# A change to a kernel

A Trainium2 kernel in Tile for eight cores. Each change is traced through the code before it is run; then its result is given, and at the end why.

## The inputs

From the reference program:

~~~python
kernel_name = 'mk_adj_preln_d2_adj_512_a20f2c'
~~~

The reference program's inputs, by name, type and shape, before any split over the cores:

~~~text
x: bfloat16 [4096, 512]
adj: bfloat16 [4096, 4096]
L0_gnn_W_Q: bfloat16 [512, 512]
L0_gnn_W_K: bfloat16 [512, 512]
L0_gnn_W_V: bfloat16 [512, 512]
L1_gnn_kernels: bfloat16 [8, 512, 64]
L1_gnn_attn_self: bfloat16 [8, 64]
L1_gnn_attn_neigh: bfloat16 [8, 64]
L1_gnn_biases: bfloat16 [8, 64]
~~~

## The kernel

This version passes the check below.

~~~python
import math
import concourse.bass as bass
import concourse.tile as tile
from concourse import mybir
from concourse.masks import make_identity
F32 = mybir.dt.float32
BF = mybir.dt.bfloat16
AF = mybir.ActivationFunctionType
OP = mybir.AluOpType
AX = mybir.AxisListType
PSUM = bass.MemoryType.PSUM
N, D, H, F = 4096, 512, 8, 64
R = 512
NT = 4
MT = 32
W65 = F + 1
FE = H * W65
PW = FE + 128
GROUPS = [list(range(8))]
LN_EPS = 1e-5
EPS = float(2.0**-52)
C_ERF = 2.0 / math.sqrt(math.pi)
def input_shard_spec():
    return {"x": (("core_a", "core_b", "hbm"), None), "adj": (("core_a", "core_b", "hbm"), None)}
def kernel(tc, ins, outs):
    nc = tc.nc
    x, adj = ins["x"], ins["adj"]
    wq, wk, wv = ins["L0_gnn_W_Q"], ins["L0_gnn_W_K"], ins["L0_gnn_W_V"]
    kern, a_self, a_neigh, bias = (
        ins["L1_gnn_kernels"], ins["L1_gnn_attn_self"], ins["L1_gnn_attn_neigh"], ins["L1_gnn_biases"],
    )
    out = outs[0]
    GATHER = "R p f -> S p R f"
    ENG = {mybir.EngineType.PE, mybir.EngineType.Activation, mybir.EngineType.DVE}
    PB = 8 * PW * 2
    HB = 24 * 1024
    EB = HB + 32 * 1024
    NB = EB + 16 * 1024
    GB = NB + 32 * 1024
    BANK = 2048
    with (
        tc.tile_pool(name="keep", bufs=1) as keep,
        tc.tile_pool(name="keep_a", bufs=1) as keep_a,
        tc.tile_pool(name="wk0", bufs=2) as wk0,
        tc.tile_pool(name="ps", bufs=1, space=PSUM) as ps,
        tc.manual_schedule(engines=ENG),
    ):
        xl = [keep.tile([128, D], BF, name=f"xl{t}") for t in range(NT)]
        for t in range(NT):
            (nc.sync, nc.scalar)[t % 2].dma_start(out=xl[t][:], in_=x[t * 128:(t + 1) * 128, :])
        identb = keep.tile([128, 128], BF, name="identb")
        identf = keep.tile([128, 128], F32, name="identf")
        eps_t = keep.tile([128, 1], F32, name="eps_t")
        mhalf = keep.tile([128, 1], F32, name="mhalf")
        nc.vector.memset(eps_t[:], LN_EPS)
        nc.vector.memset(mhalf[:], -0.5)
        make_identity(nc, identf[:])
        nc.vector.tensor_copy(identb[:], identf[:])
        wq_s = keep_a.tile([128, 4, D], BF, name="wq_s", offset=0)
        wk_s = keep_a.tile([128, 4, D], BF, name="wk_s", offset=4096)
        wkT = keep_a.tile([128, 4, D], BF, name="wkT", offset=8192)
        hqT = keep_a.tile([128, 4, R], BF, name="hqT", offset=12288)
        hTl = keep_a.tile([128, 4, 4, 128], BF, name="hTl", offset=16384)
        hl = keep_a.tile([128, 4, D], BF, name="hl", offset=20480)
        hTp = [keep_a.tile([128, 8, 4, 128], BF, name=f"hTp{c}", offset=HB + c * 8192) for c in range(NT)]
        hnp = [keep_a.tile([128, 8, D], BF, name=f"hnp{c}", offset=NB + c * 8192) for c in range(NT)]
        gT = keep_a.tile([128, 4, R], BF, name="gT", offset=GB)
        maskT = keep.tile([128, MT, R], BF, name="maskT")
        x2 = keep.tile([128, NT, D], F32, name="x2")
        pays = [keep.tile([128, PW], BF, name=f"pay{t}") for t in range(NT)]
        biasb = keep.tile([128, H * F], BF, name="biasb")
        idx = keep.tile([128, 1], F32, name="idx")
        idn = keep.tile([128, 1], F32, name="idn")
        hidx = keep.tile([128, H], F32, name="hidx")
        selS = keep.tile([128, H], F32, name="selS")
        selN = keep.tile([128, H], F32, name="selN")
        cS = keep.tile([128, 1], F32, name="cS")
        cN = keep.tile([128, 1], F32, name="cN")
        split = keep.tile([96, R], BF, name="split")
        kcat = keep.tile([128, 4, H, F], BF, name="kcat")
        w96 = keep.tile([128, 4, 96], F32, name="w96")
        wv_s = keep.tile([128, 4, D], BF, name="wv_s")
        def ln_scalars(src):
            st = wk0.tile([128, 6], F32, name="st", bufs=4)
            mv = wk0.tile([128, 2], F32, name="mv", bufs=4)
            rs = wk0.tile([128, 1], F32, name="rs", bufs=4)
            ve = wk0.tile([128, 1], F32, name="ve", bufs=4)
            nm = wk0.tile([128, 1], F32, name="nm", bufs=4)
            nc.vector.bn_stats(st[:], src)
            nc.vector.bn_aggr(mv[:], st[:])
            nc.gpsimd.tensor_tensor(ve[:], mv[:, 1:2], eps_t[:], op=OP.add)
            nc.gpsimd.tensor_tensor(rs[:], ve[:], mhalf[:], op=OP.pow)
            nc.gpsimd.tensor_scalar(nm[:], mv[:, 0:1], rs[:, 0:1], -1.0, op0=OP.mult, op1=OP.mult)
            return rs, nm
        def pt_tile():
            return ps.tile([128, 8, 128], BF, name="pt", bufs=2, offset=0)
        nc.sync.dma_start(out=wk_s[:], in_=wk[:, :].rearrange("(k p) d -> p k d", p=128))
        nc.sync.dma_start(out=wq_s[:], in_=wq[:, :].rearrange("(k p) d -> p k d", p=128))
        adjs = [wk0.tile([128, N], BF, name="adjt", bufs=2)]
        nc.sync.dma_start(out=adjs[0][:], in_=adj[0:128, :])
        lns = [ln_scalars(xl[t][:]) for t in range(NT)]
        for t in range(NT):
            rs, nm = lns[t]
            nc.scalar.activation(hl[:, t, :], xl[t][:], AF.Relu, bias=nm[:, 0:1], scale=rs[:, 0:1])
            pt = pt_tile()
            for k in range(4):
                nc.tensor.transpose(pt[:, k, :], hl[:, t, k * 128:(k + 1) * 128], identb[:])
            nc.vector.tensor_copy(hTl[:, t, :, :], pt[:, 0:4, :])
        with tc.collective(
            replica_groups=GROUPS, shared_outs=[a[:] for a in (*hTp, *hnp)], sems=8) as cc:
            for c in range(NT):
                cc.remote_dma_broadcast_einops(
                    hTp[c][:].rearrange("p r k n -> p r (k n)"), hTl[:, c, :, :].rearrange("p k n -> p (k n)"),
                    remote_sem=cc.sems[c], repeat=GATHER)
            for c in range(NT):
                cc.remote_dma_broadcast_einops(hnp[c][:], hl[:, c, :], remote_sem=cc.sems[4 + c], repeat=GATHER)
            for c in range(NT):
                cc.wait_inc(cc.sems[c], 16, acquire=[hTp[c][:]])
            for c in range(NT):
                cc.wait_inc(cc.sems[4 + c], 16, acquire=[hnp[c][:]])
        for d in range(4):
            pt = pt_tile()
            for i in range(4):
                nc.tensor.transpose(pt[:, i, :], wk_s[:, i, d * 128:(d + 1) * 128], identb[:])
            nc.scalar.copy(wkT[:, d, :], pt[:, 0:4, :].rearrange("p a b -> p (a b)"))
        def proj(w, src, dst):
            for d in range(4):
                pu = ps.tile([128, R], F32, name="pu", bufs=2, offset=2 * BANK)
                for k in range(4):
                    nc.tensor.matmul(pu[:], w[:, k, d * 128:(d + 1) * 128], src(k), start=k == 0, stop=k == 3)
                if d % 2 == 0:
                    nc.vector.tensor_copy(dst[:, d, :], pu[:])
                else:
                    last = nc.scalar.copy(dst[:, d, :], pu[:])
            return last
        gate = proj(wq_s, lambda k: hTl[:, :, k, :], hqT)
        proj(wkT, lambda k: hqT[:, k, :], gT)
        with tc.issue_after(gate.ins):
            adjs.append(wk0.tile([128, N], BF, name="adjt", bufs=2))
            nc.sync.dma_start(out=adjs[1][:], in_=adj[128:256, :])
            nc.sync.dma_start(out=wv_s[:], in_=wv[:, :].rearrange("(k p) d -> p k d", p=128))
            for k in range(4):
                nc.sync.dma_start(
                    out=kcat[:, k, :, :], in_=kern[:, k * 128:(k + 1) * 128, :].rearrange("h p f -> p h f"))
            att = keep_a.tile([128, 2, H * F], BF, name="att", offset=0)
            for i, a in enumerate((a_self, a_neigh)):
                nc.sync.dma_start(
                    out=att[:, i, :], in_=a[:, :].flatten().unsqueeze(0).to_broadcast([128, H * F]))
            nc.sync.dma_start(
                out=biasb[:], in_=bias[:, :].flatten().unsqueeze(0).to_broadcast([128, H * F]))
        def load_adj(t):
            adjs.append(wk0.tile([128, N], BF, name="adjt", bufs=2))
            nc.sync.dma_start(out=adjs[t][:], in_=adj[t * 128:(t + 1) * 128, :])
        def masks(t):
            av = adjs[t][:].rearrange("p (r c n) -> p c r n", r=8, c=NT)
            for c in range(4):
                pt = pt_tile()
                for r in range(8):
                    nc.tensor.transpose(pt[:, r, :], av[:, c, r, :], identb[:])
                nc.vector.tensor_scalar(
                    maskT[:, c * 8:(c + 1) * 8, t * 128:(t + 1) * 128], pt[:], 0.0, None, op0=OP.is_gt)
                yield
        def prep():
            nc.gpsimd.iota(
                idx[:], pattern=[[0, 1]], base=0, channel_multiplier=1, allow_small_or_imprecise_dtypes=True)
            nc.gpsimd.iota(
                hidx[:], pattern=[[1, H]], base=0, channel_multiplier=0, allow_small_or_imprecise_dtypes=True)
            for b in (32, 64):
                nc.vector.tensor_scalar(idx[b:b + 32, :], idx[b:b + 32, :], float(-b), None, op0=OP.add)
            nc.vector.tensor_scalar(idn[:], idx[:], -8.0, None, op0=OP.add)
            nc.vector.tensor_scalar(selS[:], hidx[:], idx[:, 0:1], None, op0=OP.is_equal)
            nc.vector.tensor_scalar(selN[:], hidx[:], idn[:, 0:1], None, op0=OP.is_equal)
            nc.vector.tensor_reduce(cS[:], selS[:], axis=AX.X, op=OP.add)
            nc.vector.tensor_reduce(cN[:], selN[:], axis=AX.X, op=OP.add, negate=True)
            nc.gpsimd.memset(w96[:], 0.0)
            for t in range(NT):
                nc.gpsimd.memset(pays[t][:, 0:FE], 1.0)
                nc.gpsimd.memset(pays[t][:, FE:], 0.0)
            yield
            for k in range(4):
                for i in range(2):
                    pr = keep_a.tile([128, H, F], F32, name="pr", offset=2048, bufs=2)
                    nc.gpsimd.tensor_tensor(
                        pr[:], kcat[:, k, :, :], att[:, i, :].rearrange("p (h f) -> p h f", f=F), op=OP.mult)
                    nc.vector.tensor_reduce(w96[:, k, i * 8:i * 8 + 8], pr[:], axis=AX.X, op=OP.add)
                nc.gpsimd.tensor_copy(w96[:, k, 32:48], w96[:, k, 0:16])
                nc.gpsimd.tensor_copy(w96[:, k, 64:80], w96[:, k, 0:16])
                yield
        scale = 1.0 / math.sqrt(D)
        st_ = {}
        def scores(t):
            sas = []
            mx = wk0.tile([128, 4], F32, name="mx")
            nmx = wk0.tile([128, 1], F32, name="nmx")
            sm = wk0.tile([128, 4], F32, name="sm")
            av = adjs[t][:].rearrange("p (r c n) -> p c r n", r=8, c=NT)
            st_[t] = (sas, nmx, sm, [])
            for c in range(4):
                pss = ps.tile([128, 8, 128], F32, name="pss", bufs=2, offset=4 * BANK)
                for hh in range(2):
                    for k in range(4):
                        nc.tensor.matmul(
                            pss[:, hh * 4:(hh + 1) * 4, :], gT[:, k, t * 128:(t + 1) * 128],
                            hTp[c][:, hh * 4:(hh + 1) * 4, k, :], start=k == 0, stop=k == 3)
                sa = keep_a.tile([128, 8, 128], F32, name="sa", bufs=4, offset=EB)
                sas.append(sa)
                nc.vector.tensor_tensor_reduce(
                    sa[:], pss[:], av[:, c, :, :], scale, -3.0e38, OP.mult, OP.max, mx[:, c:c + 1])
                if c == 3:
                    nc.vector.tensor_reduce(nmx[:], mx[:], axis=AX.X, op=OP.max, negate=True)
                yield
        def exp(t, c):
            sas, nmx, sm, p = st_[t]
            pc = wk0.tile([128, 8, 128], BF, name="p", bufs=4)
            p.append(pc)
            nc.scalar.activation(
                pc[:], sas[c][:], AF.Exp, bias=nmx[:, 0:1], scale=1.0, accum_out=sm[:, c:c + 1])
        def attend(t, nxt):
            p = st_[t][3]
            pu = ps.tile([128, D], F32, name="pU", offset=3 * BANK)
            st_[t] += (pu,)
            pTs = []
            def tr(c):
                pt = pt_tile()
                for r in range(8):
                    nc.tensor.transpose(pt[:, r, :], p[c][:, r, :], identb[:])
                pT = wk0.tile([128, 8, 128], BF, name="pT", bufs=3)
                nc.scalar.copy(pT[:], pt[:])
                pTs.append(pT)
            def mm(c):
                for r in range(8):
                    nc.tensor.matmul(
                        pu[:], pTs[c][:, r, :], hnp[c][:, r, :], start=c + r == 0, stop=c == 3 and r == 7)
            for c in range(5):
                if c < 4:
                    tr(c)
                    yield
                    if nxt is not None and c > 0:
                        exp(nxt, c - 1)
                if c > 0:
                    mm(c - 1)
                    yield
            if nxt is not None:
                exp(nxt, 3)
        def chain(t):
            sm, pu = st_[t][2], st_[t][4]
            rsm = wk0.tile([128, 1], F32, name="rsm")
            nc.vector.tensor_reduce(rsm[:], sm[:], axis=AX.X, op=OP.add)
            nc.vector.reciprocal(rsm[:], rsm[:])
            u = keep_a.tile([128, D], BF, name="u", offset=20736)
            nc.vector.tensor_scalar(u[:], pu[:], rsm[:, 0:1], None, op0=OP.mult)
            yield
            pt = pt_tile()
            for k in range(4):
                nc.tensor.transpose(pt[:, k, :], u[:, k * 128:(k + 1) * 128], identb[:])
            uT = keep_a.tile([128, 4, 128], BF, name="uT", offset=21760)
            nc.scalar.copy(uT[:], pt[:, 0:4, :])
            yield
            po = ps.tile([128, D], F32, name="po", offset=2 * BANK)
            for k in range(4):
                nc.tensor.matmul(po[:], uT[:, k, :], wv_s[:, k, :], start=k == 0, stop=k == 3)
            nc.vector.tensor_tensor(x2[:, t, :], po[:], xl[t][:], op=OP.add)
            rs, nm = ln_scalars(x2[:, t, :])
            yield
            h2 = wk0.tile([128, D], F32, name="h2", bufs=1)
            nc.scalar.activation(h2[:], x2[:, t, :], AF.Relu, bias=nm[:, 0:1], scale=rs[:, 0:1])
            yield
            ptf = ps.tile([128, 4, 128], F32, name="ptf", offset=2 * BANK)
            for k in range(4):
                nc.tensor.transpose(ptf[:, k, :], h2[:, k * 128:(k + 1) * 128], identf[:])
            h2Tf = wk0.tile([128, 4, 128], F32, name="h2Tf", bufs=1)
            h2Tb = keep_a.tile([128, 4, 128], BF, name="h2Tb", offset=22784)
            nc.vector.tensor_copy(h2Tf[:], ptf[:])
            nc.scalar.copy(h2Tb[:], h2Tf[:])
            yield
            pa = ps.tile([96, 128], F32, name="pt", bufs=2, offset=0)
            for k in range(4):
                nc.tensor.matmul(pa[:], w96[:, k, :], h2Tf[:, k, :], start=k == 0, stop=k == 3)
            pf = ps.tile([128, D], F32, name="pf", offset=2 * BANK)
            for k in range(4):
                nc.tensor.matmul(
                    pf[:], h2Tb[:, k, :], kcat[:, k, :, :].rearrange("p h f -> p (h f)"),
                    start=k == 0, stop=k == 3)
            nc.scalar.copy(
                pays[t][:, 0:FE].rearrange("p (h w) -> p h w", w=W65)[:, :, 0:F],
                pf[:].rearrange("p (h f) -> p h f", f=F))
            sl = slice(t * 128, (t + 1) * 128)
            sp = split[:, sl]
            r1 = wk0.tile([96, 128], F32, name="r1", bufs=1)
            mid = wk0.tile([96, 128], BF, name="mid", bufs=1)
            nc.vector.tensor_copy(sp, pa[:])
            nc.vector.tensor_tensor(r1[:], pa[:], sp, op=OP.subtract)
            nc.vector.tensor_copy(mid[:], r1[:])
            nc.vector.tensor_copy(split[32:64, sl], mid[32:64, :])
            nc.vector.tensor_tensor(split[64:96, sl], r1[64:96, :], mid[64:96, :], op=OP.subtract)
            nc.vector.tensor_scalar(
                pays[t][0:96, FE:], sp, cN[0:96, 0:1], cS[0:96, 0:1], op0=OP.mult, op1=OP.add)
            yield
        def weave(order, **gens):
            for ch in order.replace(" ", ""):
                next(gens[ch], None)
        heads_of = [(0, 1), (2, 3), (4, 5), (6,), (7,)]
        full = [(g, min(3, MT - g), 0, NT) for g in range(0, MT, 3)]
        late = [(0, 12, 3, 1), (12, 12, 3, 1), (24, 3, 0, NT), (27, 3, 0, NT), (30, 2, 0, NT)]
        early = [(h, g, 2, 0, 3) for lo, hi in ((0, 16), (16, 24)) for h in (0, 1) for g in range(lo, hi, 2)]
        accs, rsels = {}, {}
        stage, pend, fresh, nz = [], [], set(), [0]
        def rsel_for(h, lo, hi):
            if h not in rsels:
                rsels[h] = keep_a.tile([96, R], BF, name="rsel", bufs=4, offset=EB + 12288)
            nc.vector.tensor_scalar(
                rsels[h][:, lo:hi], split[:, lo:hi], selS[0:96, h:h + 1], selN[0:96, h:h + 1],
                op0=OP.mult, op1=OP.add)
        def group_z(h, j0, n, t0, nt, two_bank, first, last):
            w = nt * 128
            if two_bank:
                z = ps.tile([128, 2, 512], F32, name="ze", bufs=2, offset=4 * BANK)
                zv = z[:, :, 0:w]
                zs = [z[:, i, 0:w] for i in range(n)]
            else:
                z = ps.tile([128, 3 * 512], F32, name=f"z{nz[0] % 2}", offset=(4 * BANK, 0)[nz[0] % 2])
                nz[0] += 1
                zv = z[:, 0:n * w].rearrange("p (n w) -> p n w", w=w)
                zs = [z[:, i * w:(i + 1) * w] for i in range(n)]
            for i in range(n):
                j = j0 + i
                nc.tensor.matmul(
                    zs[i], payall[j // 8][0:96, j % 8, FE:], rsels[h][:, t0 * 128:t0 * 128 + w],
                    start=True, stop=True)
            e = keep_a.tile([128, 3 * R], BF, name="e", bufs=3, offset=HB + 2 * PB)
            ev = e[:, 0:n * w].rearrange("p (n w) -> p n w", w=w)
            nc.scalar.activation(ev, zv, AF.Derivative_Erf)
            stage.append((h, j0, n, t0, nt, ev, first, last))
        def group_mask():
            h, j0, n, t0, nt, ev, first, last = stage.pop(0)
            w = nt * 128
            m = keep_a.tile([128, 3 * R], BF, name="m", bufs=4, offset=EB)
            mv = m[:, 0:n * w].rearrange("p (n w) -> p n w", w=w)
            nc.vector.tensor_tensor(mv, ev, maskT[:, j0:j0 + n, t0 * 128:t0 * 128 + w], op=OP.mult)
            pend.append((h, j0, n, t0, nt, mv, first, last))
        def acc_of(h, t):
            bank = (3 if t < 3 else 7) if h < 2 else (3, 7)[h % 2]
            if bank not in accs:
                shape = ([128, 6, W65] if t < 3 else [128, 2, W65]) if h < 2 else [128, NT, W65]
                accs[bank] = ps.tile(shape, F32, name=f"acc{bank}", offset=bank * BANK)
                fresh.add(bank)
            return bank, accs[bank], (h * 3 + t if t < 3 else h) if h < 2 else t
        def group_main():
            h, j0, n, t0, nt, mv, first, last = pend.pop(0)
            for i in range(n):
                j = j0 + i
                for q in range(nt):
                    bank, acc, slot = acc_of(h, t0 + q)
                    nc.tensor.matmul(
                        acc[:, slot, :], mv[:, i, q * 128:(q + 1) * 128],
                        payall[j // 8][:, j % 8, h * W65:(h + 1) * W65],
                        start=bank in fresh, stop=last and i == n - 1, skip_group_check=True)
                    fresh.discard(bank)
            return h if last else None
        def flush(keep_n):
            while len(stage) > min(1, keep_n):
                group_mask()
            while len(pend) > max(keep_n - 1, 0):
                done = group_main()
                if done is not None:
                    fin.append(finish(done))
            for f in list(fin):
                if next(f, 1) or keep_n == 0:
                    for _ in f:
                        pass
                    fin.remove(f)
        def finish(h):
            if h < 2:
                segs = [(accs[3][:, h * 3:h * 3 + 3, :], 0, 3), (accs[7][:, h:h + 1, :], 3, 1)]
                if h == 1:
                    accs.clear()
            else:
                segs = [(accs.pop((3, 7)[h % 2])[:], 0, NT)]
            i = next(i for i, g in enumerate(heads_of) if h in g)
            dst = mine[i][:, :, heads_of[i].index(h), :]
            hs = slice(h * F, (h + 1) * F)
            if h != 1:
                yield 0
            den = wk0.tile([128, NT], F32, name="den")
            y = wk0.tile([128, NT, F], F32, name="y")
            for acc, t, n in segs:
                nc.vector.tensor_scalar(den[:, t:t + n], acc[:, :, F], EPS * C_ERF, None, op0=OP.add)
            nc.vector.reciprocal(den[:], den[:])
            if h != 1:
                yield 0
            for acc, t, n in segs:
                nc.vector.tensor_tensor(
                    y[:, t:t + n, :], acc[:, :, 0:F], den[:, t:t + n].unsqueeze(2).to_broadcast([128, n, F]),
                    op=OP.mult)
            yield 0
            nc.vector.tensor_tensor(y[:], y[:], biasb[:, hs].unsqueeze(1).to_broadcast([128, NT, F]), op=OP.add)
            yield 0
            nc.vector.scalar_tensor_tensor(dst, y[:], 0.0, x2[:, :, hs], op0=OP.max, op1=OP.add)
            if h == heads_of[i][-1]:
                ship(i)
        s0, m0 = scores(0), masks(0)
        weave("mmsmsmsss", s=s0, m=m0)
        for c in range(4):
            exp(0, c)
        pg = prep()
        weave("ssps", s=(s1 := scores(1)), p=pg)
        load_adj(2)
        a0, a1, a2, a3 = attend(0, 1), attend(1, 2), attend(2, 3), attend(3, None)
        m1, m2, m3 = masks(1), masks(2), masks(3)
        c0, c1, c2, c3 = (chain(t) for t in range(4))
        weave("ttstttptptttp", t=a0, s=s1, p=pg)
        weave("csmcsmcsmttcpsm", s=scores(2), c=c0, m=m1, t=a1, p=pg)
        load_adj(3)
        weave("tcttctttt", t=a1, c=c0)
        weave("csmcsmcsmttcsm", s=scores(3), c=c1, m=m2, t=a2)
        payall = [
            keep_a.tile([128, 8, PW], BF, name=f"payall{t}", offset=(0, PB, HB, HB + PB)[t]) for t in range(NT)]
        with tc.collective(
            replica_groups=GROUPS, shared_outs=[a[:] for a in payall], sems=4) as cc:
            def send(t):
                cc.remote_dma_broadcast_einops(payall[t][:], pays[t][:], remote_sem=cc.sems[t], repeat=GATHER)
            def recv(t):
                cc.wait_inc(cc.sems[t], 16, acquire=[payall[t][:]])
            send(0)
            weave("tcttctttt", t=a2, c=c1)
            dummy = wk0.tile([128, 1], F32, name="dummy")
            nc.scalar.activation(dummy[:], st_[3][2][:, 0:1], AF.Derivative_Erf)
            send(1)
            weave("cttctcttctnctctt", t=a3, c=c2, n=m3)
            send(2)
            recv(0)
            recv(1)
            recv(2)
            fin = []
            def early_groups():
                rsel_for(0, 0, 384)
                rsel_for(1, 0, 384)
                for g in early:
                    group_z(*g, True, False, False)
                    flush(3)
                    yield
            eg = early_groups()
            weave("cncnnceeeececeeceeeeeeeeeeeeeeee", c=c3, n=m3, e=eg)
            send(3)
            recv(3)
        every = [
            keep_a.tile([128, 8, NT * len(g) * F], BF, name=f"every{i}", offset=NB + 4096 * g[0])
            for i, g in enumerate(heads_of)]
        mine = [
            keep_a.tile([128, NT, len(g), F], BF, name=f"mine{i}", offset=GB + 512 * g[0])
            for i, g in enumerate(heads_of)]
        with tc.collective(
            replica_groups=GROUPS, shared_outs=[a[:] for a in every], sems=len(heads_of)) as cc:
            def ship(i):
                cc.remote_dma_broadcast_einops(
                    every[i][:], mine[i][:].rearrange("p t h f -> p (t h f)"), remote_sem=cc.sems[i], repeat=GATHER)
            rsel_for(0, 384, 512)
            rsel_for(1, 384, 512)
            work = [(0, g) for g in late[0:2]] + [(1, g) for g in late[0:2]]
            work += [(0, g) for g in late[2:]] + [(1, g) for g in late[2:]]
            work += [(h, g) for h in range(2, H) for g in full]
            for h, g in work:
                if g[0] == 24 and 0 < h < H - 1:
                    rsel_for(h + 1, 0, R)
                group_z(h, *g, False, False, g[0] + g[1] == MT)
                flush(3)
            flush(0)
            for i, g in enumerate(heads_of):
                cc.wait_inc(cc.sems[i], 16, acquire=[every[i][:]])
                nc.sync.dma_start(
                    out=out[:, g[0] * F:(g[-1] + 1) * F].rearrange("(r t p) d -> p (r t) d", r=8, p=128),
                    in_=every[i][:].rearrange("p r (t d) -> p (r t) d", t=NT))
~~~

## The check

Each version is built for the chip and then run in the instruction-level simulator with its race detector on. The run must end, and the outputs must be finite and agree with the reference within bounds. A version can fail by a data race, a semaphore race, a deadlock, NaN or inf, wrong values, a read of memory that it has not written, or a refusal by the build. The simulator fills memory that was never written with NaN and refuses most reads of bytes that still belong to an earlier tile. Tile gives a tile its slot at its first write; tiles of one tag take their slots in the order in which the code first writes them, while other ready work may be reordered; a deadlock over slots is found when the kernel is built.

## Change 1, to the kernel above

~~~diff
--- before.py
+++ after.py
@@ -50,8 +50,8 @@
             (nc.sync, nc.scalar)[t % 2].dma_start(out=xl[t][:], in_=x[t * 128:(t + 1) * 128, :])
         identb = keep.tile([128, 128], BF, name="identb")
         identf = keep.tile([128, 128], F32, name="identf")
-        eps_t = keep.tile([128, 1], F32, name="eps_t")
-        mhalf = keep.tile([128, 1], F32, name="mhalf")
+        eps_t = keep.tile([128, 2], F32, name="eps_t")
+        mhalf = keep.tile([128, 2], F32, name="mhalf")
         nc.vector.memset(eps_t[:], LN_EPS)
         nc.vector.memset(mhalf[:], -0.5)
         make_identity(nc, identf[:])
@@ -80,32 +80,48 @@
         kcat = keep.tile([128, 4, H, F], BF, name="kcat")
         w96 = keep.tile([128, 4, 96], F32, name="w96")
         wv_s = keep.tile([128, 4, D], BF, name="wv_s")
-        def ln_scalars(src):
-            st = wk0.tile([128, 6], F32, name="st", bufs=4)
-            mv = wk0.tile([128, 2], F32, name="mv", bufs=4)
-            rs = wk0.tile([128, 1], F32, name="rs", bufs=4)
-            ve = wk0.tile([128, 1], F32, name="ve", bufs=4)
-            nm = wk0.tile([128, 1], F32, name="nm", bufs=4)
-            nc.vector.bn_stats(st[:], src)
-            nc.vector.bn_aggr(mv[:], st[:])
-            nc.gpsimd.tensor_tensor(ve[:], mv[:, 1:2], eps_t[:], op=OP.add)
-            nc.gpsimd.tensor_tensor(rs[:], ve[:], mhalf[:], op=OP.pow)
-            nc.gpsimd.tensor_scalar(nm[:], mv[:, 0:1], rs[:, 0:1], -1.0, op0=OP.mult, op1=OP.mult)
-            return rs, nm
+        def ln_scalars(srcs):
+            n = len(srcs)
+            st = wk0.tile([128, n, 6], F32, name="st")
+            mv = wk0.tile([128, n, 2], F32, name="mv")
+            rs = wk0.tile([128, n], F32, name="rs")
+            ve = wk0.tile([128, n], F32, name="ve")
+            nm = wk0.tile([128, n], F32, name="nm")
+            for i, src in enumerate(srcs):
+                nc.vector.bn_stats(st[:, i, :], src)
+                nc.vector.bn_aggr(mv[:, i, :], st[:, i, :])
+            nc.gpsimd.tensor_tensor(ve[:], mv[:, :, 1], eps_t[:, 0:n], op=OP.add)
+            nc.gpsimd.tensor_tensor(rs[:], ve[:], mhalf[:, 0:n], op=OP.pow)
+            if n == 1:
+                nc.gpsimd.tensor_scalar(nm[:], mv[:, :, 0], rs[:, 0:1], -1.0, op0=OP.mult, op1=OP.mult)
+            else:
+                nc.vector.scalar_tensor_tensor(nm[:], mv[:, :, 0], -1.0, rs[:], op0=OP.mult, op1=OP.mult)
+            return [(rs[:, i:i + 1], nm[:, i:i + 1]) for i in range(n)]
         def pt_tile():
             return ps.tile([128, 8, 128], BF, name="pt", bufs=2, offset=0)
         nc.sync.dma_start(out=wk_s[:], in_=wk[:, :].rearrange("(k p) d -> p k d", p=128))
         nc.sync.dma_start(out=wq_s[:], in_=wq[:, :].rearrange("(k p) d -> p k d", p=128))
         adjs = [wk0.tile([128, N], BF, name="adjt", bufs=2)]
         nc.sync.dma_start(out=adjs[0][:], in_=adj[0:128, :])
-        lns = [ln_scalars(xl[t][:]) for t in range(NT)]
+        def wk_tr(d):
+            pt = pt_tile()
+            for i in range(4):
+                nc.tensor.transpose(pt[:, i, :], wk_s[:, i, d * 128:(d + 1) * 128], identb[:])
+            nc.scalar.copy(wkT[:, d, :], pt[:, 0:4, :].rearrange("p a b -> p (a b)"))
+        lns = ln_scalars([xl[0][:], xl[1][:]]) + ln_scalars([xl[2][:], xl[3][:]])
         for t in range(NT):
             rs, nm = lns[t]
-            nc.scalar.activation(hl[:, t, :], xl[t][:], AF.Relu, bias=nm[:, 0:1], scale=rs[:, 0:1])
+            nc.scalar.activation(hl[:, t, :], xl[t][:], AF.Relu, bias=nm, scale=rs)
+        for t in range(NT):
             pt = pt_tile()
             for k in range(4):
                 nc.tensor.transpose(pt[:, k, :], hl[:, t, k * 128:(k + 1) * 128], identb[:])
             nc.vector.tensor_copy(hTl[:, t, :, :], pt[:, 0:4, :])
+            if t == 1:
+                wk_tr(0)
+        wk_tr(1)
+        wk_tr(2)
+        wk_tr(3)
         with tc.collective(
             replica_groups=GROUPS, shared_outs=[a[:] for a in (*hTp, *hnp)], sems=8) as cc:
             for c in range(NT):
@@ -118,11 +134,6 @@
                 cc.wait_inc(cc.sems[c], 16, acquire=[hTp[c][:]])
             for c in range(NT):
                 cc.wait_inc(cc.sems[4 + c], 16, acquire=[hnp[c][:]])
-        for d in range(4):
-            pt = pt_tile()
-            for i in range(4):
-                nc.tensor.transpose(pt[:, i, :], wk_s[:, i, d * 128:(d + 1) * 128], identb[:])
-            nc.scalar.copy(wkT[:, d, :], pt[:, 0:4, :].rearrange("p a b -> p (a b)"))
         def proj(w, src, dst):
             for d in range(4):
                 pu = ps.tile([128, R], F32, name="pu", bufs=2, offset=2 * BANK)
@@ -260,10 +271,10 @@
             for k in range(4):
                 nc.tensor.matmul(po[:], uT[:, k, :], wv_s[:, k, :], start=k == 0, stop=k == 3)
             nc.vector.tensor_tensor(x2[:, t, :], po[:], xl[t][:], op=OP.add)
-            rs, nm = ln_scalars(x2[:, t, :])
+            ((rs, nm),) = ln_scalars([x2[:, t, :]])
             yield
             h2 = wk0.tile([128, D], F32, name="h2", bufs=1)
-            nc.scalar.activation(h2[:], x2[:, t, :], AF.Relu, bias=nm[:, 0:1], scale=rs[:, 0:1])
+            nc.scalar.activation(h2[:], x2[:, t, :], AF.Relu, bias=nm, scale=rs)
             yield
             ptf = ps.tile([128, 4, 128], F32, name="ptf", offset=2 * BANK)
             for k in range(4):
@@ -311,25 +322,28 @@
             nc.vector.tensor_scalar(
                 rsels[h][:, lo:hi], split[:, lo:hi], selS[0:96, h:h + 1], selN[0:96, h:h + 1],
                 op0=OP.mult, op1=OP.add)
-        def group_z(h, j0, n, t0, nt, two_bank, first, last):
+        def group_z(h, j0, n, t0, nt, one_bank, first, last):
             w = nt * 128
-            if two_bank:
-                z = ps.tile([128, 2, 512], F32, name="ze", bufs=2, offset=4 * BANK)
-                zv = z[:, :, 0:w]
-                zs = [z[:, i, 0:w] for i in range(n)]
+            e = keep_a.tile([128, 3 * R], BF, name="e", bufs=3, offset=HB + 2 * PB)
+            ev = e[:, 0:n * w].rearrange("p (n w) -> p n w", w=w)
+            if one_bank:
+                for i in range(n):
+                    z = ps.tile([128, 512], F32, name="ze", bufs=3, offset=4 * BANK)
+                    nc.tensor.matmul(
+                        z[:, 0:w], payall[(j0 + i) // 8][0:96, (j0 + i) % 8, FE:],
+                        rsels[h][:, t0 * 128:t0 * 128 + w], start=True, stop=True)
+                    nc.scalar.activation(ev[:, i, :], z[:, 0:w], AF.Derivative_Erf)
             else:
                 z = ps.tile([128, 3 * 512], F32, name=f"z{nz[0] % 2}", offset=(4 * BANK, 0)[nz[0] % 2])
                 nz[0] += 1
                 zv = z[:, 0:n * w].rearrange("p (n w) -> p n w", w=w)
                 zs = [z[:, i * w:(i + 1) * w] for i in range(n)]
-            for i in range(n):
-                j = j0 + i
-                nc.tensor.matmul(
-                    zs[i], payall[j // 8][0:96, j % 8, FE:], rsels[h][:, t0 * 128:t0 * 128 + w],
-                    start=True, stop=True)
-            e = keep_a.tile([128, 3 * R], BF, name="e", bufs=3, offset=HB + 2 * PB)
-            ev = e[:, 0:n * w].rearrange("p (n w) -> p n w", w=w)
-            nc.scalar.activation(ev, zv, AF.Derivative_Erf)
+                for i in range(n):
+                    j = j0 + i
+                    nc.tensor.matmul(
+                        zs[i], payall[j // 8][0:96, j % 8, FE:], rsels[h][:, t0 * 128:t0 * 128 + w],
+                        start=True, stop=True)
+                nc.scalar.activation(ev, zv, AF.Derivative_Erf)
             stage.append((h, j0, n, t0, nt, ev, first, last))
         def group_mask():
             h, j0, n, t0, nt, ev, first, last = stage.pop(0)
@@ -339,7 +353,7 @@
             nc.vector.tensor_tensor(mv, ev, maskT[:, j0:j0 + n, t0 * 128:t0 * 128 + w], op=OP.mult)
             pend.append((h, j0, n, t0, nt, mv, first, last))
         def acc_of(h, t):
-            bank = (3 if t < 3 else 7) if h < 2 else (3, 7)[h % 2]
+            bank = (7 if t < 3 else 3) if h < 2 else (3, 7)[h % 2]
             if bank not in accs:
                 shape = ([128, 6, W65] if t < 3 else [128, 2, W65]) if h < 2 else [128, NT, W65]
                 accs[bank] = ps.tile(shape, F32, name=f"acc{bank}", offset=bank * BANK)
@@ -371,7 +385,7 @@
                     fin.remove(f)
         def finish(h):
             if h < 2:
-                segs = [(accs[3][:, h * 3:h * 3 + 3, :], 0, 3), (accs[7][:, h:h + 1, :], 3, 1)]
+                segs = [(accs[7][:, h * 3:h * 3 + 3, :], 0, 3), (accs[3][:, h:h + 1, :], 3, 1)]
                 if h == 1:
                     accs.clear()
             else:
@@ -409,10 +423,10 @@
         m1, m2, m3 = masks(1), masks(2), masks(3)
         c0, c1, c2, c3 = (chain(t) for t in range(4))
         weave("ttstttptptttp", t=a0, s=s1, p=pg)
-        weave("csmcsmcsmttcpsm", s=scores(2), c=c0, m=m1, t=a1, p=pg)
+        weave("cmsmcsmcsttcpsm", s=scores(2), c=c0, m=m1, t=a1, p=pg)
         load_adj(3)
         weave("tcttctttt", t=a1, c=c0)
-        weave("csmcsmcsmttcsm", s=scores(3), c=c1, m=m2, t=a2)
+        weave("cmsmcsmcsttcsm", s=scores(3), c=c1, m=m2, t=a2)
         payall = [
             keep_a.tile([128, 8, PW], BF, name=f"payall{t}", offset=(0, PB, HB, HB + PB)[t]) for t in range(NT)]
         with tc.collective(
@@ -426,11 +440,8 @@
             dummy = wk0.tile([128, 1], F32, name="dummy")
             nc.scalar.activation(dummy[:], st_[3][2][:, 0:1], AF.Derivative_Erf)
             send(1)
-            weave("cttctcttctnctctt", t=a3, c=c2, n=m3)
-            send(2)
             recv(0)
             recv(1)
-            recv(2)
             fin = []
             def early_groups():
                 rsel_for(0, 0, 384)
@@ -440,7 +451,12 @@
                     flush(3)
                     yield
             eg = early_groups()
-            weave("cncnnceeeececeeceeeeeeeeeeeeeeee", c=c3, n=m3, e=eg)
+            weave("cttctcettectectnectet", t=a3, c=c2, n=m3, e=eg)
+            send(2)
+            recv(2)
+            weave("cncneneceeeeceeceec", c=c3, n=m3, e=eg)
+            for _ in eg:
+                pass
             send(3)
             recv(3)
         every = [
~~~

### Trace

1. The diff, hunk by hunk.
- `eps_t`, `mhalf` become `[128, 2]`.
- `ln_scalars` takes a list. Tags `st`, `mv`, `rs`, `ve`, `nm` gain a width n and drop from bufs=4 to the pool's 2. For n=2, `nm` is made by VectorE.
- `wk_tr(d)` replaces the loop after the first collective. It touches tag `pt`, `wk_s` and `wkT`.
- `hl` activations are split from the transposes.
- `chain` uses the new call.
- `group_z`: `ze` becomes `[128, 512]` F32, bufs=3, at bank 4. There is one activation per j, and `e` is allocated first.
- `acc_of` and `finish`: for h < 2, banks 3 and 7 are swapped.
- The weave strings for scores(2) and scores(3) are reordered.
- The last weaves: `recv(0)` and `recv(1)` come before chain 2, early groups start among a3 and c2, and `send(2)`/`recv(2)` follow.

2. LayerNorm operands. `mv[:, :, 1]` is `[128, n]`, matching `eps_t[:, 0:n]` and `ve`. The returned `rs[:, i:i+1]` is `[128, 1]`, a legal pointer operand for the activation. Every element of `st`, `mv`, `ve`, `rs` and `nm` is written before it is read. All are SBUF tiles, so GpSimd touches no PSUM. Two startup calls use two slots, and both pairs are consumed by the four activations before chain(0) asks again. Nothing is missing here.

3. `wk_tr` before the collective: are its inputs present? `wk_s` is loaded by `nc.sync.dma_start(out=wk_s[:]...)` above it, and `identb` is made at the top. `wkT` at 8192..12288 overlaps neither `hTl` (16384..20480) nor `hl` (20480..24576). Tag `pt` cycles two banks: t0, t1, wk0, t2, t3, wk1, wk2, wk3. Each tile is emptied by a copy in the same body, so no slot cycle arises.

4. Reordered weaves. "cmsmcsmcsttcpsm" has c=4, s=4, m=4, t=2, p=1. "cmsmcsmcsttcsm" has c=4, s=4, m=4, t=2. These equal the old counts. The following "tcttctttt" adds c=2, so c0 and c1 reach six steps before their sends, and t=7, so a2 reaches nine and issues its trailing `exp(3, 3)`. Prep has 1+3+1 = 5 steps, all of it.

5. PSUM banks. `ze` is 512×4 = 2048 bytes, so three slots fill banks 4, 5 and 6. The early accumulator is `[128, 6, 65]` F32 = 1560 bytes in bank 7. `pU` of attend(3) sits in bank 3, which the early groups (t < 3) no longer use; bank 3 gets its accumulator only in the late work. `pt` uses banks 0 and 1, and `po`/`ptf`/`pf` use bank 2. `pss` held banks 4..7, with its last use in scores(3), whose four steps are done. The swap is consistent between `acc_of` and `finish`: bank 7 gives slots h*3..h*3+2, bank 3 gives slot h.

6. SBUF reuse by the early groups. PB = 8×648×2 = 10368, so `e` starts at 24576+20736 = 45312, and three slots of 3072 end at 54528, inside the old `hTp`. The last reader of `hTp` is scores(3), already issued. `m` occupies 57344..69632 and `rsel` 69632..73728, both inside the old `sa`. The last `sa` reads are exp(3, c), issued in a2. `hnp` starts at 73728 and is untouched, so a3 can still read it.

7. Payload arrival. The first weave is c t t c t c e t t e c t e c t n e c t e t: t=9, c=6, e=5, n=1. Five early groups, h=0 and g=0,2,4,6,8, read `payall[0]` and `payall[1]` only; both were received beforehand. `payall[2]` is first read by the 17th group, after `recv(2)`. c2 finishes at its sixth c, before `send(2)`. Payloads are in order.

8. What else does the first e read? `early_groups` opens with `rsel_for(0, 0, 384)` and `rsel_for(1, 0, 384)`. Each executes `nc.vector.tensor_scalar(rsels[h][:, lo:hi], split[:, lo:hi], ...)`, reading `split[:, 0:384]`: columns of t = 0, 1 and 2. Who writes columns 256:384? Only chain(2), with `sl = slice(256, 384)`, at `nc.vector.tensor_copy(sp, pa[:])` and the `split[32:64, sl]`, `split[64:96, sl]` lines after it. Those lie after chain's fifth yield, so they belong to its sixth step.

9. Position check. c2 appears in no earlier weave. In the first weave its steps fall at positions 1, 4, 6, 11, 14 and 18. The first e is position 7. By then chain(2) has run three steps: `u`, `uT`, and `po`/`x2`/LayerNorm. The `split` write comes at position 18, eleven places later.

10. Could the scheduler rescue this? `manual_schedule` names PE, Activation and DVE, and both the read and the write are DVE instructions, traced read first. Dependencies follow the trace order, so the later write becomes a write after the read and is held behind it. In the version before, "cttctcttctnctctt" finished c2 before `eg` was created; that ordering is what vanished.

11. Could other bytes or a later refresh cover it? `split` is a `keep` tile with bufs=1, with no memset and no earlier whole-tile write; t=0 and t=1 fill only 0:256. `rsel_for` is later called for heads 0 and 1 only on 384:512. The early tuples are `(h, g, 2, 0, 3)`, so w = 384, and every early `group_z` feeds columns 256:384 of `rsels[h]` to the matmul. The unwritten bytes are thus consumed for t=2 of heads 0 and 1.

12. Remaining places. n for m3 totals 1+3 = 4. The second weave has c=6 for c3 and ten e, and the drain loop finishes the 24 early groups. The late t=3 groups call `rsel_for(.., 384, 512)` after c3. No second fault appears.

13. Forecast: the certain fault, on every schedule, is the read by `rsel_for(0, 0, 384)` of `split[:, 256:384]` before chain(2) has written it. Memory never written holds NaN in the simulator, so NaN downstream is the consequence, but the unwritten read is met first. No race is expected, since the tracked order is consistent, merely the wrong way round.

Verdict before the run: it reads memory that it has not written, or goes out of bounds (chance of passing: 3 in 100).

### Result

The version read memory that it had not written, or went out of bounds.

~~~text
concourse.bass_interp.WorkerFailure: Worker process crashed during simulation: 1 (exit code 1), 2 (exit code 1), 3 (exit code 1), 4 (exit code 1), 5 (exit code 1), 6 (exit code 1), 7 (exit code 1), 8 (exit code 1)
Worker 1 raised RuntimeError: Attempt to read data for sbuf tensor split_156 (id: 43) accessed memory that's partially uninitialized
(The other workers' errors are in this exception's `raised`, and on stderr.)
~~~

## Trying a fix

Steps 8 and 9 found this fault: split_156 (id: 43) is the `split` tile, and columns 256:384 are the uninitialized part. Every `e` must follow the sixth `c` of c2; the early tuples and `recv` lines can stay.

~~~diff
--- before.py
+++ after.py
@@ -452,5 +452,5 @@
                     yield
             eg = early_groups()
-            weave("cttctcettectectnectet", t=a3, c=c2, n=m3, e=eg)
+            weave("cttctcttctctnceteteee", t=a3, c=c2, n=m3, e=eg)
             send(2)
             recv(2)
~~~

The sixth `c` now writes `split[:, 256:384]` before the first `e` reads it. Counts stay c=6, t=9, n=1, e=5, so later weaves see the same state. Groups 0 to 4 still need only `payall[0]` and `payall[1]`, and banks 4 to 7 stay clear of a3 in banks 0, 1 and 3. The remaining risk is a second fault hidden in the new `ze` slots or the swapped accumulators; recounting finds none. Chance of passing: 88 in 100.

The patched version passed the check.

The run bears out the cause and cures the fault: the sixth `c` is letter 14, the first `e` letter 15. It gives up the overlap of `e` with c2 and keeps the five groups before `send(2)`, two of them ahead of a `t` of a3. "Every `e` must follow" holds while the early tuples use w = 384. Narrowing the range in the two `rsel_for` calls alone would not mend it, because each early `group_z` would still read columns 256:384 of `rsels[h]`. The patched version was not run on a chip.

## Why change 1 failed

The rule that unwritten bytes may as a rule not be read is the checker's. The first kernel kept it by letter order: "cttctcttctnctctt" ran all six `c` of c2 before `eg` existed.

A chip would be harmed as well (not run): `rsels` for heads 0 and 1 would be built from leftover bytes at t = 2, and the later calls for these heads compute only 384:512.

The trace in hindsight. The forecast was right. Step 9 decided it, and step 11 shut the escape: `split` has one buffer, and nothing else fills the missing columns before the read. Both steps hold. The recount agrees: nine `t` and one `n` in the first weave, ten `e` in the second, `e` from 45312 to 54528, 1560 bytes in bank 7. The message settles which buffer was read early, but does not reach the places of steps 2 to 6. The patched version leaves those lines as they were and passes, which shows them clean in the simulator only.

To carry over. When work in a hand-woven schedule is moved ahead of a producer, compare the whole column range that each moved step reads with the steps the producer has finished at that letter, not only the order of received payloads.
